# A change to a kernel

A Trainium2 kernel in Tile for eight cores. Each change is traced through the code before it is run; then its result is given, and at the end why.

## The inputs

From the reference program:

~~~python
kernel_name = 'mk_flamingo_gated_d1_seqx_r4_9f9e9b'
~~~

The reference program's inputs, by name, type and shape, before any split over the cores:

~~~text
x: bfloat16 [4, 1024, 256]
ctx_1024: bfloat16 [4, 154, 256]
g_xattn: bfloat16 [1]
g_ffn: bfloat16 [1]
L0_xattn_Wq: bfloat16 [256, 256]
L0_xattn_bq: bfloat16 [256]
L0_xattn_Wk: bfloat16 [256, 256]
L0_xattn_bk: bfloat16 [256]
L0_xattn_Wv: bfloat16 [256, 256]
L0_xattn_bv: bfloat16 [256]
L0_xattn_Wo: bfloat16 [256, 256]
L0_xattn_bo: bfloat16 [256]
L0_ffn_W1: bfloat16 [256, 1024]
L0_ffn_b1: bfloat16 [1024]
L0_ffn_A1: bfloat16 [3, 256, 8]
L0_ffn_B1: bfloat16 [3, 8, 1024]
L0_ffn_R1: bfloat16 [256, 3]
L0_ffn_W2: bfloat16 [1024, 256]
L0_ffn_b2: bfloat16 [256]
L0_ffn_A2: bfloat16 [3, 1024, 8]
L0_ffn_B2: bfloat16 [3, 8, 256]
L0_ffn_R2: bfloat16 [1024, 3]
~~~

## The kernel

This version passes the check below. Lines that stand in the diff are not repeated here, as marked.

~~~python
import numpy as np
import ml_dtypes
from concourse import bass, mybir
from concourse.libnrt import PhysicalAddress, logical_to_physical_core_id
from concourse.kernels.custom_comms.operand import get_peer_info
BF = mybir.dt.bfloat16
F32 = mybir.dt.float32
ACTF = mybir.ActivationFunctionType
ALU = mybir.AluOpType
AX = mybir.AxisListType
D = 256
T = 512
NT = 4
H = 16
HD = 16
HV = HD + 1
S = 154
S0 = 128
SR = S - S0
FF = 1024
NX = 3
RK = 8
MR = 32
NZ = NX * RK
# ... lines 25 to 31 stand in the diff
        "ctx_1024": (("core_a", "core_b"), None, None),
    }
def _tables():
    half = HD // 2
    base = (np.arange(0, HD, 2, dtype=np.float64) + 0.4 * HD) / (1.4 * HD)
    inv = 1.0 / 10000.0 ** (np.arange(half, dtype=np.float64) / half)
    def tab(pos, down, mul):
        sc = base[:, None] ** (pos[None, :] / 256.0)
        if down:
            sc = 1.0 / sc
        ang = inv[:, None] * pos[None, :]
        c = np.repeat(np.cos(ang) * sc * mul, 2, axis=0)
        s = np.repeat(np.sin(ang) * sc * mul, 2, axis=0)
        return np.stack([np.tile(c, (8, 1)), np.tile(s, (8, 1))], axis=1)
    tok = (np.arange(128)[None, :] * NT + np.arange(NT)[:, None]).reshape(-1)
    q = np.stack([tab(tok + hb * T, False, HD**-0.5) for hb in range(2)])
    k = tab(np.arange(S), True, 1.0)
    ident = np.eye(128)
    rot = np.zeros((128, 128))
    for i in range(64):
        rot[2 * i + 1, 2 * i] = -1.0
        rot[2 * i, 2 * i + 1] = 1.0
    mask = (np.arange(128)[:, None] // HD == np.arange(8)[None, :]).astype(np.float64)
    b = lambda a: np.ascontiguousarray(a).astype(ml_dtypes.bfloat16)
    return b(q.reshape(2, 128, 2 * T)), b(np.concatenate([ident, rot, mask, k.reshape(128, 2 * S)], axis=1))
def kernel(tc, ins, outs):
    nc = tc.nc
    out = outs[0]
    qtab_np, const_np = _tables()
    qtab_d = nc.inline_tensor(qtab_np, name="qtab_c")
    const_d = nc.inline_tensor(const_np, name="const_c")
    with (
        tc.sbuf_pool(name="w", bufs=1) as wp,
        tc.sbuf_pool(name="tmp", bufs=3) as tp,
        tc.psum_pool(name="sc", bufs=3) as bp,
        tc.psum_pool(name="z", bufs=1) as zp,
        tc.psum_pool(name="acc", bufs=2) as ap,
        tc.psum_pool(name="ps", bufs=2) as pp,
    ):
        warm = wp.tile([128, 256], BF, name="warm")
        nc.vector.memset(warm[:], 0.0)
        eps = wp.tile([128, 1], F32, name="eps")
        nc.vector.memset(eps[:], 1e-5)
        x_sb = wp.tile([128, NT, D], BF, name="x_sb")
        xv = ins["x"][0].rearrange("(p j) d -> p j d", j=NT)
        wn = {}
        def load_w(n):
            wn[n] = wp.tile([128, 2, D], BF, name="n" + n)
            nc.sync.dma_start(out=wn[n][:], in_=ins["L0_xattn_" + n].rearrange("(c p) e -> p c e", p=128))
        const = wp.tile([128, 264 + 2 * S], BF, name="const")
        ctx0 = wp.tile([128, D], BF, name="ctx0")
        ctx1 = wp.tile([128, D], BF, name="ctx1")
        nc.vector.memset(ctx1[:], 0.0)
        bqk = wp.tile([128, 4], BF, name="bqk")
        bv = wp.tile([128, 2], BF, name="bv")
        bo = wp.tile([128, D], BF, name="bo")
        g = wp.tile([128, 2], BF, name="g")
        qtab = wp.tile([128, 2, T], BF, name="qtab")
        w1 = wp.tile([128, 2, FF], BF, name="w1")
        w2 = wp.tile([128, 8, NW], BF, name="w2")
        a1t = wp.tile([128, NX, 2, RK], BF, name="a1t")
        r1t = wp.tile([128, 2, NX], BF, name="r1t")
        a2t = wp.tile([128, NX, 8, RK], BF, name="a2t")
        r2t = wp.tile([128, 8, NX], BF, name="r2t")
        b1a = wp.tile([128, FF], BF, name="b1a")
        b2a = wp.tile([128, D], BF, name="b2a")
        kr = wp.tile([128, H, 32], BF, name="kr")
        vaug = wp.tile([128, H, HV], BF, name="vaug")
        vrem = wp.tile([128, 4, 4, HV], BF, name="vrem")
        zg = [wp.tile([128, NT, 128], BF, name=f"zg{k}") for k in range(2)]
        with nc.allow_non_contiguous_dma(reason="small bias columns"):
            nc.gpsimd.dma_start(out=bqk[:, 0:2], in_=ins["L0_xattn_bq"].rearrange("(c p) -> p c", p=128))
            nc.gpsimd.dma_start(out=bqk[:, 2:4], in_=ins["L0_xattn_bk"].rearrange("(c p) -> p c", p=128))
        nc.gpsimd.memset(kr[:], 0.0)
        nc.gpsimd.memset(b1a[:], 0.0)
        nc.gpsimd.memset(b2a[:], 0.0)
# ... lines 108 to 122 stand in the diff
            load_w("Wo")
            nc.sync.dma_start(out=bv[:], in_=ins["L0_xattn_bv"].rearrange("(c p) -> p c", p=128))
            nc.sync.dma_start(out=bo[:], in_=ins["L0_xattn_bo"][:].partition_broadcast(128))
            nc.sync.dma_start(out=g[:, 0:1], in_=ins["g_xattn"][:].partition_broadcast(128))
            nc.sync.dma_start(out=g[:, 1:2], in_=ins["g_ffn"][:].partition_broadcast(128))
            nc.sync.dma_start(out=w1[:], in_=ins["L0_ffn_W1"].rearrange("(p c) h -> p c h", c=2))
            nc.sync.dma_start(out=a1t[:], in_=ins["L0_ffn_A1"].rearrange("e (p c) r -> p e c r", c=2))
            nc.sync.dma_start(out=r1t[:], in_=ins["L0_ffn_R1"].rearrange("(p c) e -> p c e", c=2))
            nc.sync.dma_start(out=b1a[0:NZ, :], in_=ins["L0_ffn_B1"].rearrange("e r h -> (e r) h"))
            nc.sync.dma_start(out=b1a[NZ : NZ + 1, :], in_=ins["L0_ffn_b1"][None, :])
            nc.sync.dma_start(out=w2[:, :, 0:D], in_=ins["L0_ffn_W2"].rearrange("(p c) o -> p c o", c=8))
            nc.sync.dma_start(out=a2t[:], in_=ins["L0_ffn_A2"].rearrange("e (p c) r -> p e c r", c=8))
            nc.sync.dma_start(out=r2t[:], in_=ins["L0_ffn_R2"].rearrange("(p c) e -> p c e", c=8))
            nc.sync.dma_start(out=b2a[0:NZ, :], in_=ins["L0_ffn_B2"].rearrange("e r h -> (e r) h"))
            nc.sync.dma_start(out=b2a[NZ : NZ + 1, :], in_=ins["L0_ffn_b2"][None, :])
        ident = const[:, 0:128]
        rotm = const[:, 128:256]
        mask8 = const[:, 256:264]
        ktab = const[:, 264:].rearrange("p (a s) -> p a s", a=2)
        ps = ap.tile([128, 256], F32, name="acc")
        for i in range(13):
            nc.tensor.matmul(ps[:], warm[:, 0:128], warm[:], start=True, stop=True)
        nc.gpsimd.memset(vaug[:], 1.0)
        nc.gpsimd.memset(vrem[:], 0.0)
        for i in range(4):
# ... lines 148 to 348 stand in the diff
        x1 = wp.tile([128, NT, D], BF, name="x1")
        x1T = wp.tile([128, 2, T], BF, name="x1T")
        rs2 = wp.tile([128, NT, 2], F32, name="rs2")
# ... lines 352 to 382 stand in the diff
                else:
# ... lines 384 to 450 stand in the diff
            recv = cc.sems[k]
            for arm in tc.SwitchCoreId([mybir.EngineType.Pool, mybir.EngineType.SP], n=256):
                rank = arm.logical % 8
                if rank == 0:
                    if k == 0:
                        cc.wait_entry_barrier(synchronizes=[])
                    total = 0
                    me = arm.logical
                    for r in range(1, 8):
                        src = PhysicalAddress.from_phys(
                            logical_to_physical_core_id(me + r, arm.node_id_4, trn_type="TRN2"), node_id=arm.pa.node_id
                        )
                        total += bin(get_peer_info(src, arm.pa).peer_dma_mask & mask_bits).count("1")
                    cc.wait_inc(recv, total, acquire=[every[k][:]])
                    nc.sync.dma_start(out=ov[:, 0, j0:j1, :], in_=mine[:, j0:j1, :])
                    nc.sync.dma_start(out=ov[:, 1:8, j0:j1, :], in_=every[k][:])
                else:
                    dst = PhysicalAddress.from_phys(
                        logical_to_physical_core_id(arm.logical - rank, arm.node_id_4, trn_type="TRN2"),
                        node_id=arm.pa.node_id,
                    )
                    to = get_peer_info(arm.pa, dst)
                    cc.remote_dma(
                        every[k][:, rank - 1], mine[:, j0:j1, :], remote_sem=recv,
                        pid=to.peer_pid, routing_id=to.peer_routing_id, dma_engine_mask=to.peer_dma_mask & mask_bits,
# ... lines 476 to 494 stand in the diff
~~~

## The check

Each version is built for the chip and then run in the instruction-level simulator with its race detector on. The run must end, and the outputs must be finite and agree with the reference within bounds. A version can fail by a data race, a semaphore race, a deadlock, NaN or inf, wrong values, a read of memory that it has not written, or a refusal by the build. The simulator fills memory that was never written with NaN and refuses most reads of bytes that still belong to an earlier tile. Tile gives a tile its slot at its first write; tiles of one tag take their slots in the order in which the code first writes them, while other ready work may be reordered; a deadlock over slots is found when the kernel is built.

## Change 1, to the kernel above

~~~diff
--- before.py
+++ after.py
@@ -25,7 +25,13 @@
 NW = D + NZ + NX
 QGROUPS = ((0, 1), (1, 2), (2, 4))
 PIECES = ((0, 2), (2, 3), (3, 4))
-SBLOCKS = tuple(range(4 * i, 4 * i + 4) for i in range(5))
+SC_AT = (
+    (7.3, 7.7, 8.75, 9.1, 9.45),
+    (11.1, 11.6, 12.1, 12.6, 13.1),
+    (15.0, 15.6, 16.2, 16.8, 17.4),
+    (18.2, 18.8, 19.4, 20.0, 20.6),
+)
+POST_AT = (10.9, 14.0, 18.2, 21.6)
 def input_shard_spec():
     return {
         "x": (("core_a", "core_b"), "hbm", None),
@@ -108,15 +114,14 @@
         nc.sync.dma_start(out=x_sb[:, 0:2, :], in_=xv[:, 0:2, :])
         nc.sync.dma_start(out=const[:], in_=const_d[:, :])
         load_w("Wq")
+        load_w("Wk")
         nc.sync.dma_start(out=ctx0[:], in_=ins["ctx_1024"][0, 0:S0, :])
         nc.sync.dma_start(out=ctx1[:SR, :], in_=ins["ctx_1024"][0, S0:S, :])
-        load_w("Wk")
         pid = nc.scalar.partition_id()
-        nc.scalar.dma_start(
-            out=qtab[:],
-            in_=qtab_d[bass.ds(pid % 2, 1)].rearrange("o p (a t) -> p (o a) t", a=2),
-        )
+        qsrc = qtab_d[bass.ds(pid % 2, 1)].rearrange("o p (a t) -> p (o a) t", a=2)
+        nc.scalar.dma_start(out=qtab[:, :, 0:256], in_=qsrc[:, :, 0:256])
         nc.scalar.preload_act_table_set("natural_log_exp_and_others")
+        nc.scalar.dma_start(out=qtab[:, :, 256:512], in_=qsrc[:, :, 256:512])
         with nc.allow_non_contiguous_dma(reason="small weights"):
             load_w("Wv")
             nc.sync.dma_start(out=x_sb[:, 2:4, :], in_=xv[:, 2:4, :])
@@ -148,201 +153,213 @@
             nc.gpsimd.memset(vrem[32 * i : 32 * i + SR, :, i, HD:], 1.0)
         maskm = wp.tile([128, 8, S0], BF, name="maskm")
         nc.gpsimd.tensor_copy(maskm[:], mask8.unsqueeze(2).to_broadcast([128, 8, S0]))
-        def stats(src, tag, n):
+        steps = []
+        def step(t, fn, *args):
+            steps.append((t, len(steps), fn, args))
+        tl = {}
+        def copy_act(dst, src):
+            nc.scalar.copy(dst, src)
+        def copy_dve(dst, src):
+            nc.vector.tensor_copy(dst, src)
+        xn = wp.tile([128, NT, D], BF, name="xn")
+        xnT = wp.tile([128, 2, T], BF, name="xnT")
+        qx = wp.tile([128, 2, T], BF, name="qx")
+        def bn(src, tag, n):
             st = tp.tile([128, n, 6], F32, name="st" + tag)
             mv = tp.tile([128, n, 2], F32, name="mv" + tag)
-            lv = tp.tile([128, n], F32, name="lv" + tag)
             for j in range(n):
                 nc.vector.bn_stats(st[:, j, :], src[:, j, :])
                 nc.vector.bn_aggr(mv[:, j, :], st[:, j, :])
+            return mv
+        def logvar(mv, tag, n):
+            lv = tp.tile([128, n], F32, name="lv" + tag)
             nc.scalar.activation(lv[:], mv[:, :, 1], ACTF.Ln, bias=eps[:])
-            return mv, lv
-        def layernorm(src, dst, j0, j1):
+            return lv
+        def ln_stats(j0, j1):
+            tl["mv", j0] = bn(x_sb[:, j0:j1, :], "1", j1 - j0)
+        def ln_rstd(j0, j1):
+            lv = logvar(tl["mv", j0], "1", j1 - j0)
+            rs = tl["rs", j0] = tp.tile([128, j1 - j0], F32, name="rs")
+            nc.scalar.activation(rs[:], lv[:], ACTF.Exp, scale=-0.5)
+        def ln_apply(j0, j1):
+            mv, rs = tl["mv", j0], tl["rs", j0]
+            for j in range(j1 - j0):
+                nc.vector.tensor_scalar(
+                    xn[:, j0 + j, :], x_sb[:, j0 + j, :], mv[:, j, 0:1], rs[:, j : j + 1], ALU.subtract, ALU.mult
+                )
+        def tr_tokens(key, src, strided, j0, j1):
             n = j1 - j0
-            mv, lv = stats(src[:, j0:j1, :], "1", n)
-            rs = tp.tile([128, n], F32, name="rs")
-            nc.scalar.activation(rs[:], lv[:], ACTF.Exp, scale=-0.5)
-            for j in range(n):
-                nc.vector.tensor_scalar(
-                    dst[:, j0 + j, :], src[:, j0 + j, :], mv[:, j, 0:1], rs[:, j : j + 1], ALU.subtract, ALU.mult
-                )
-        def transpose_tokens(src, dst, strided, j0, j1, copy):
-            n = j1 - j0
-            ps = pp.tile([128, 2, n, 128], BF, name="ps")
+            ps = tl[key] = pp.tile([128, 2, n, 128], BF, name="ps")
             for c in range(2):
                 for j in range(n):
                     cols = src[:, j0 + j, c::2] if strided else src[:, j0 + j, c * 128 : (c + 1) * 128]
                     nc.tensor.transpose(ps[:, c, j, :], cols, ident)
-            copy(dst[:, :, j0 * 128 : j1 * 128], ps[:].rearrange("p c j t -> p c (j t)"))
-        xn = wp.tile([128, NT, D], BF, name="xn")
-        xnT = wp.tile([128, 2, T], BF, name="xnT")
-        qx = wp.tile([128, 2, T], BF, name="qx")
-        wqkT = {}
-        def transpose_qk(n, copies):
-            w = wp.tile([128, 2, 2, 256], BF, name=n + "T")
-            for c in range(2):
-                ps = bp.tile([128, 2, 256], F32, name="sc")
+        def tr_copy(key, dst, j0, j1, copy):
+            copy(dst[:, :, j0 * 128 : j1 * 128], tl[key][:].rearrange("p c j t -> p c (j t)"))
+        wqkT = {n: wp.tile([128, 2, 2, 256], BF, name=n + "T") for n in ("Wq", "Wk")}
+        wvT = wp.tile([128, 2, D], BF, name="wvT")
+        woT = wp.tile([128, 2, D], BF, name="woT")
+        def tr_qk(n, c):
+            ps = tl[n, c] = bp.tile([128, 2, 256], F32, name="sc")
+            for fc in range(2):
+                nc.tensor.matmul(ps[:, fc, :], wn[n][:, fc, c::2], const[:, 0:256], start=True, stop=True)
+        def tr_vo(n):
+            ps = tl[n] = ap.tile([128, 2, D], F32, name="acc")
+            for c in range(2):
                 for fc in range(2):
-                    nc.tensor.matmul(ps[:, fc, :], wn[n][:, fc, c::2], const[:, 0:256], start=True, stop=True)
-                copies[c](w[:, c], ps[:])
-            wqkT[n] = w
-        def qproj(j0, j1, act=(), eng=None):
+                    src = wn[n][:, fc, c::2] if n == "Wv" else wn[n][:, fc, c * 128 : (c + 1) * 128]
+                    nc.tensor.matmul(ps[:, c, fc * 128 : (fc + 1) * 128], src, ident, start=True, stop=True)
+        bcol = wp.tile([128, 2, 4], F32, name="bcol")
+        def bias_cols():
+            ps = tl["bcol"] = ap.tile([128, 2, 4], F32, name="acc")
+            nc.tensor.matmul(ps[:, 0, :], ident, bqk[:], start=True, stop=True)
+            nc.tensor.matmul(ps[:, 1, :], rotm, bqk[:], start=True, stop=True)
+        def q_mm(j0, j1, fc):
             c0, c1 = j0 * 128, j1 * 128
-            n = c1 - c0
-            qt = tp.tile([128, 2, 2, n], BF, name="qt")
-            for fc in range(2):
-                ps = pp.tile([128, 2, n], F32, name="ps")
+            ps = tl["q", j0, fc] = pp.tile([128, 2, c1 - c0], F32, name="ps")
+            for r in range(2):
+                for c in range(2):
+                    nc.tensor.matmul(
+                        ps[:, r, :], wqkT["Wq"][:, c, fc, r * 128 : (r + 1) * 128], xnT[:, c, c0:c1],
+                        start=(c == 0), stop=(c == 1),
+                    )
+        def q_bias_act(j0, j1, fc):
+            qt = tl["qt", j0, fc] = tp.tile([128, 2, (j1 - j0) * 128], BF, name="qt")
+            for r in range(2):
+                nc.scalar.activation(qt[:, r, :], tl["q", j0, fc][:, r, :], ACTF.Identity, bias=bcol[:, r, fc : fc + 1])
+        def q_rope(j0, j1, fc, dve):
+            c0, c1 = j0 * 128, j1 * 128
+            if dve:
+                qt = tp.tile([128, 2, c1 - c0], BF, name="qt")
                 for r in range(2):
-                    for c in range(2):
-                        nc.tensor.matmul(
-                            ps[:, r, :], wqkT["Wq"][:, c, fc, r * 128 : (r + 1) * 128], xnT[:, c, c0:c1],
-                            start=(c == 0), stop=(c == 1),
-                        )
-                for r in range(2):
-                    if fc in act:
-                        nc.scalar.activation(qt[:, fc, r, :], ps[:, r, :], ACTF.Identity, bias=bcol[:, r, fc : fc + 1])
-                    else:
-                        nc.vector.scalar_tensor_tensor(
-                            qt[:, fc, r, :], ps[:, r, :], bcol[:, r, fc : fc + 1], qtab[:, r, c0:c1], ALU.add, ALU.mult
-                        )
-                if fc in act:
-                    nc.vector.tensor_tensor(qt[:, fc], qt[:, fc], qtab[:, :, c0:c1], ALU.mult)
-                (eng or nc.vector).tensor_tensor(qx[:, fc, c0:c1], qt[:, fc, 0, :], qt[:, fc, 1, :], ALU.add)
-        layernorm(x_sb, xn, *QGROUPS[0])
-        transpose_qk("Wq", (nc.scalar.copy, nc.scalar.copy))
-        transpose_tokens(xn, xnT, True, *QGROUPS[0], nc.vector.tensor_copy)
-        bcol = wp.tile([128, 2, 4], F32, name="bcol")
+                    nc.vector.scalar_tensor_tensor(
+                        qt[:, r, :], tl["q", j0, fc][:, r, :], bcol[:, r, fc : fc + 1], qtab[:, r, c0:c1], ALU.add, ALU.mult
+                    )
+            else:
+                qt = tl["qt", j0, fc]
+                nc.vector.tensor_tensor(qt[:], qt[:], qtab[:, :, c0:c1], ALU.mult)
+            nc.vector.tensor_tensor(qx[:, fc, c0:c1], qt[:, 0, :], qt[:, 1, :], ALU.add)
         cT = wp.tile([128, 2, 2, 128], BF, name="cT")
-        ps = pp.tile([128, 2, 2, 128], BF, name="ps")
-        for c in range(2):
-            nc.tensor.transpose(ps[:, c, 0, :], ctx0[:, c::2], ident)
-            nc.tensor.transpose(ps[:, c, 1, :], ctx1[:, c::2], ident)
-        nc.vector.tensor_copy(cT[:, :, 0, :], ps[:, :, 0, :])
-        nc.vector.tensor_copy(
-            cT[:, :, 1, :].rearrange("p c (i s) -> p c i s", i=4),
-            ps[:, :, 1, 0:32].unsqueeze(2).to_broadcast([128, 2, 4, 32]),
-        )
-        transpose_qk("Wk", (nc.vector.tensor_copy, nc.scalar.copy))
-        ps = ap.tile([128, 2, 4], F32, name="acc")
-        nc.tensor.matmul(ps[:, 0, :], ident, bqk[:], start=True, stop=True)
-        nc.tensor.matmul(ps[:, 1, :], rotm, bqk[:], start=True, stop=True)
-        nc.vector.tensor_copy(bcol[:], ps[:])
         cTf = cT[:].rearrange("p c a s -> p c (a s)")
         kt = wp.tile([128, 2, 2, S], BF, name="kt")
         kx = wp.tile([128, 2, S], BF, name="kx")
         kblk = wp.tile([128, H, S0], BF, name="kblk")
-        def kproj(fc):
-            ps = bp.tile([128, 2, S], F32, name="sc")
+        def ctx_tr():
+            ps = tl["ctx"] = pp.tile([128, 2, 2, 128], BF, name="ps")
+            for c in range(2):
+                nc.tensor.transpose(ps[:, c, 0, :], ctx0[:, c::2], ident)
+                nc.tensor.transpose(ps[:, c, 1, :], ctx1[:, c::2], ident)
+        def ctx_copy():
+            ps = tl["ctx"]
+            nc.vector.tensor_copy(cT[:, :, 0, :], ps[:, :, 0, :])
+            nc.vector.tensor_copy(
+                cT[:, :, 1, :].rearrange("p c (i s) -> p c i s", i=4),
+                ps[:, :, 1, 0:32].unsqueeze(2).to_broadcast([128, 2, 4, 32]),
+            )
+        def k_mm(fc):
+            ps = tl["k", fc] = bp.tile([128, 2, S], F32, name="sc")
             for r in range(2):
                 for c in range(2):
                     nc.tensor.matmul(
                         ps[:, r, :], wqkT["Wk"][:, c, fc, r * 128 : (r + 1) * 128], cTf[:, c, 0:S],
                         start=(c == 0), stop=(c == 1),
                     )
+        def k_bias(fc):
             for r in range(2):
-                nc.scalar.activation(kt[:, fc, r, :], ps[:, r, :], ACTF.Identity, bias=bcol[:, r, 2 + fc : 3 + fc])
+                nc.scalar.activation(
+                    kt[:, fc, r, :], tl["k", fc][:, r, :], ACTF.Identity, bias=bcol[:, r, 2 + fc : 3 + fc]
+                )
+        def k_rope(fc):
             nc.vector.tensor_tensor(kt[:, fc], kt[:, fc], ktab, ALU.mult)
             nc.vector.tensor_tensor(kx[:, fc, :], kt[:, fc, 0, :], kt[:, fc, 1, :], ALU.add)
-        def kmask(fc, i):
+        def k_mask(fc, i):
             nc.vector.tensor_tensor(
                 kblk[:, fc * 8 + i * 4 : fc * 8 + i * 4 + 4, :],
                 kx[:, fc, 0:S0].unsqueeze(1).to_broadcast([128, 4, S0]), maskm[:, i * 4 : i * 4 + 4, :], ALU.mult,
             )
-        P = [[None] * 20 for _ in range(NT)]
-        def scores_exp(j):
-            c0, c1 = j * 128, j * 128 + 128
-            for rng in SBLOCKS:
-                ps = bp.tile([128, len(rng), 128], F32, name="sc")
-                p = tp.tile([128, len(rng), 128], BF, name="p", bufs=15)
-                for k, b in enumerate(rng):
-                    if b < H:
-                        lhs, fc = kblk[:, b, :], b // 8
-                    else:
-                        i = b - H
-                        lhs, fc = kr[:, 4 * i : 4 * i + 4, :].rearrange("p h s -> p (h s)"), i // 2
-                    nc.tensor.matmul(ps[:, k, :], lhs, qx[:, fc, c0:c1], start=True, stop=True)
-                    P[j][b] = p[:, k, :]
-                nc.scalar.activation(p[:], ps[:], ACTF.Exp)
-                yield
-        def prep(j0, j1, act, eng):
-            layernorm(x_sb, xn, j0, j1)
-            transpose_tokens(xn, xnT, True, j0, j1, nc.vector.tensor_copy)
-            qproj(j0, j1, act, eng)
-        sc = scores_exp(0)
-        kproj(0)
-        qproj(*QGROUPS[0], (1,))
-        kmask(0, 0)
-        kproj(1)
-        next(sc)
-        kmask(0, 1)
-        next(sc)
-        kmask(1, 0)
-        next(sc)
-        kmask(1, 1)
-        nc.vector.tensor_tensor(
-            kr[:].rearrange("p (c h) s -> p c h s", c=2)[:, :, :, 0:SR],
-            kx[:, :, S0:].unsqueeze(2).to_broadcast([128, 2, 8, SR]),
-            maskm[:, :, 0:SR].unsqueeze(1).to_broadcast([128, 2, 8, SR]),
-            ALU.mult,
-        )
-        next(sc)
-        next(sc)
-        prep(*QGROUPS[1], (), nc.vector)
-        wvT = wp.tile([128, 2, D], BF, name="wvT")
-        woT = wp.tile([128, 2, D], BF, name="woT")
+        def k_rem():
+            nc.vector.tensor_tensor(
+                kr[:].rearrange("p (c h) s -> p c h s", c=2)[:, :, :, 0:SR],
+                kx[:, :, S0:].unsqueeze(2).to_broadcast([128, 2, 8, SR]),
+                maskm[:, :, 0:SR].unsqueeze(1).to_broadcast([128, 2, 8, SR]),
+                ALU.mult,
+            )
         v1 = wp.tile([128, D], BF, name="v1")
-        def transpose_vo(n, w, copy):
-            ps = ap.tile([128, 2, D], F32, name="acc")
-            for c in range(2):
-                for fc in range(2):
-                    src = wn[n][:, fc, c::2] if n == "Wv" else wn[n][:, fc, c * 128 : (c + 1) * 128]
-                    nc.tensor.matmul(ps[:, c, fc * 128 : (fc + 1) * 128], src, ident, start=True, stop=True)
-            copy(w[:], ps[:])
-        transpose_vo("Wv", wvT, nc.scalar.copy)
-        ps = ap.tile([128, 2, D], F32, name="acc")
-        for i in range(2):
-            for c in range(2):
-                nc.tensor.matmul(ps[:, i, :], cT[:, c, i, :], wvT[:, c, :], start=(c == 0), stop=(c == 1))
-        nc.scalar.copy(vaug[:, :, 0:HD], ps[:, 0, :].rearrange("p (h d) -> p h d", h=H))
-        nc.scalar.copy(v1[:], ps[:, 1, :])
-        for k in range(4):
-            nc.gpsimd.tensor_copy(
-                vrem[32 * k : 32 * k + 32, :, k, 0:HD],
-                v1[32 * k : 32 * k + 32, :].rearrange("p (g i d) -> p g i d", g=4, i=4)[:, :, k, :],
-            )
-        prep(*QGROUPS[2], (), nc.gpsimd)
-        transpose_vo("Wo", woT, nc.scalar.copy)
+        def v_mm():
+            ps = tl["v"] = ap.tile([128, 2, D], F32, name="acc")
+            for i in range(2):
+                for c in range(2):
+                    nc.tensor.matmul(ps[:, i, :], cT[:, c, i, :], wvT[:, c, :], start=(c == 0), stop=(c == 1))
+        def v_copy(i):
+            if i == 0:
+                nc.scalar.copy(vaug[:, :, 0:HD], tl["v"][:, 0, :].rearrange("p (h d) -> p h d", h=H))
+            else:
+                nc.scalar.copy(v1[:], tl["v"][:, 1, :])
+                for k in range(4):
+                    nc.gpsimd.tensor_copy(
+                        vrem[32 * k : 32 * k + 32, :, k, 0:HD],
+                        v1[32 * k : 32 * k + 32, :].rearrange("p (g i d) -> p g i d", g=4, i=4)[:, :, k, :],
+                    )
         bvr = wp.tile([128, 2, 128], BF, name="bvr")
-        nc.gpsimd.tensor_copy(bvr[:], bv[:].unsqueeze(2).to_broadcast([128, 2, 128]))
-        ps = ap.tile([128, D], F32, name="acc")
-        for fc in range(2):
-            nc.tensor.matmul(ps[:], bvr[:, fc, :], woT[:, fc, :], start=(fc == 0), stop=(fc == 1))
         crow = wp.tile([128, D], BF, name="crow")
-        nc.vector.tensor_tensor(crow[:], ps[:], bo[:], ALU.add)
-        for z in zg:
-            nc.gpsimd.memset(z[:], 0.0)
+        def crow_mm():
+            nc.gpsimd.tensor_copy(bvr[:], bv[:].unsqueeze(2).to_broadcast([128, 2, 128]))
+            ps = tl["crow"] = ap.tile([128, D], F32, name="acc")
+            for fc in range(2):
+                nc.tensor.matmul(ps[:], bvr[:, fc, :], woT[:, fc, :], start=(fc == 0), stop=(fc == 1))
+        def crow_add():
+            nc.vector.tensor_tensor(crow[:], tl["crow"][:], bo[:], ALU.add)
+        tg = wp.tile([128, 2], F32, name="tg")
+        def tanh_exp():
+            nc.scalar.activation(tg[:], g[:], ACTF.Exp, scale=2.0)
+        def tanh_rest():
+            nc.vector.tensor_scalar(tg[:], tg[:], 1.0, None, ALU.add)
+            nc.vector.reciprocal(tg[:], tg[:])
+            nc.vector.tensor_scalar(tg[:], tg[:], -2.0, 1.0, ALU.mult, ALU.add)
         nones = wp.tile([128, 128], BF, name="nones")
-        nc.gpsimd.memset(nones[:], -1.0)
-        for q in range(2):
-            ps = ap.tile([128, 512], F32, name="acc")
-            for c in range(2):
-                nc.tensor.matmul(ps[:], nones[:], w1[:, c, q * 512 : (q + 1) * 512], start=(c == 0), stop=(c == 1))
-            nc.scalar.copy(b1a[MR : MR + 1, q * 512 : (q + 1) * 512], ps[MR : MR + 1, :])
         ar1 = wp.tile([128, 2, NZ + NX], BF, name="ar1")
         ar1r = wp.tile([128, 2, NZ + NX], BF, name="ar1r")
-        nc.gpsimd.tensor_scalar(
-            ar1r[:, :, 0:NZ].rearrange("p c (e r) -> p e c r", e=NX), a1t[:], 1.0 / RK, None, ALU.mult
-        )
-        nc.gpsimd.tensor_copy(ar1r[:, :, NZ:], r1t[:])
-        ps = ap.tile([128, NZ + NX], F32, name="acc")
-        for c in range(2):
-            nc.tensor.matmul(ps[:], nones[:], ar1r[:, c, :], start=(c == 0), stop=(c == 1))
-        for c in range(2):
-            nc.vector.scalar_tensor_tensor(ar1[:, c, :], ps[:], 1.0 / D, ar1r[:, c, :], ALU.mult, ALU.add)
-        nc.gpsimd.tensor_scalar(
-            w2[:, :, D : D + NZ].rearrange("p c (e r) -> p e c r", e=NX), a2t[:], 1.0 / RK, None, ALU.mult
-        )
-        nc.gpsimd.tensor_copy(w2[:, :, D + NZ :], r2t[:])
+        def pool_ffn():
+            nc.gpsimd.memset(nones[:], -1.0)
+            for z in zg:
+                nc.gpsimd.memset(z[:], 0.0)
+            nc.gpsimd.tensor_scalar(
+                ar1r[:, :, 0:NZ].rearrange("p c (e r) -> p e c r", e=NX), a1t[:], 1.0 / RK, None, ALU.mult
+            )
+            nc.gpsimd.tensor_copy(ar1r[:, :, NZ:], r1t[:])
+            nc.gpsimd.tensor_scalar(
+                w2[:, :, D : D + NZ].rearrange("p c (e r) -> p e c r", e=NX), a2t[:], 1.0 / RK, None, ALU.mult
+            )
+            nc.gpsimd.tensor_copy(w2[:, :, D + NZ :], r2t[:])
+        def w1_sum(q):
+            ps = tl["w1s", q] = ap.tile([128, 512], F32, name="acc")
+            for c in range(2):
+                nc.tensor.matmul(ps[:], nones[:], w1[:, c, q * 512 : (q + 1) * 512], start=(c == 0), stop=(c == 1))
+        def w1_sum_copy(q):
+            nc.scalar.copy(b1a[MR : MR + 1, q * 512 : (q + 1) * 512], tl["w1s", q][MR : MR + 1, :])
+        def ar_sum():
+            ps = tl["ars"] = ap.tile([128, NZ + NX], F32, name="acc")
+            for c in range(2):
+                nc.tensor.matmul(ps[:], nones[:], ar1r[:, c, :], start=(c == 0), stop=(c == 1))
+        def ar_centre():
+            for c in range(2):
+                nc.vector.scalar_tensor_tensor(ar1[:, c, :], tl["ars"][:], 1.0 / D, ar1r[:, c, :], ALU.mult, ALU.add)
+        P = [[None] * 20 for _ in range(NT)]
+        def scores(j, q):
+            c0, c1 = j * 128, j * 128 + 128
+            ps = tl["s", j, q] = bp.tile([128, 4, 128], F32, name="sc")
+            for k in range(4):
+                if q < 4:
+                    b = 4 * q + k
+                    lhs, fc = kblk[:, b, :], b // 8
+                else:
+                    lhs, fc = kr[:, 4 * k : 4 * k + 4, :].rearrange("p h s -> p (h s)"), k // 2
+                nc.tensor.matmul(ps[:, k, :], lhs, qx[:, fc, c0:c1], start=True, stop=True)
+        def exps(j, q):
+            p = tp.tile([128, 4, 128], BF, name="p", bufs=20)
+            nc.scalar.activation(p[:], tl["s", j, q][:], ACTF.Exp)
+            for k in range(4):
+                P[j][4 * q + k] = p[:, k, :]
         at = wp.tile([128, NT, D], BF, name="at")
         rc = wp.tile([128, NT, H], F32, name="rc")
         aT = wp.tile([128, 2, T], BF, name="aT")
@@ -352,31 +369,8 @@
         zT = wp.tile([128, 2, NT, 128], BF, name="zT")
         hT = wp.tile([128, 8, T], BF, name="hT")
         mine = wp.tile([128, NT, D], BF, name="mine")
-        tg = wp.tile([128, 2], F32, name="tg")
-        nc.scalar.activation(tg[:], g[:], ACTF.Exp, scale=2.0)
-        nc.vector.tensor_scalar(tg[:], tg[:], 1.0, None, ALU.add)
-        nc.vector.reciprocal(tg[:], tg[:])
-        nc.vector.tensor_scalar(tg[:], tg[:], -2.0, 1.0, ALU.mult, ALU.add)
-        def gates(zl, l, j):
-            nm = tp.tile([128, 1], F32, name="nm")
-            ge = tp.tile([128, NX], F32, name="ge")
-            gs = tp.tile([128, 1], F32, name="gs")
-            nc.vector.tensor_reduce(nm[:], zl[:, NZ:], AX.X, ALU.max, negate=True)
-            nc.vector.tensor_tensor(nm[:], nm[:], rs2[:, j, 0:1], ALU.mult)
-            nc.scalar.activation(ge[:], zl[:, NZ:], ACTF.Exp, bias=nm[:], scale=rs2[:, j, 0:1], accum_out=gs[:])
-            nc.vector.reciprocal(gs[:], gs[:])
-            nc.vector.scalar_tensor_tensor(
-                zg[l][:, j, 0:NZ].rearrange("p (e r) -> p e r", e=NX),
-                zl[:, 0:NZ].rearrange("p (e r) -> p e r", e=NX),
-                gs[:], ge[:].unsqueeze(2).to_broadcast([128, NX, RK]), ALU.mult, ALU.mult,
-            )
-        def gates_t(l, j):
-            pz = pp.tile([128, 128], BF, name="ps")
-            nc.tensor.transpose(pz[:], zg[l][:, j, :], ident)
-            nc.vector.tensor_copy(zT[:, l, j, :], pz[:])
-        def post(j):
-            t0, t1 = j * 128, j * 128 + 128
-            ps = ap.tile([128, H * HV], F32, name="acc")
+        def av_mm(j):
+            ps = tl["av", j] = ap.tile([128, H * HV], F32, name="acc")
             for b in range(20):
                 if b < H:
                     o, rhs = ps[:, b * HV : (b + 1) * HV], vaug[:, b, :]
@@ -384,67 +378,182 @@
                     i = b - H
                     o, rhs = ps[:, i * 4 * HV : (i + 1) * 4 * HV], vrem[:, i].rearrange("p h d -> p (h d)")
                 nc.tensor.matmul(o, P[j][b], rhs, start=(b == 0), stop=(b >= H), skip_group_check=True)
-            psv = ps[:].rearrange("p (h d) -> p h d", h=H)
+        def av_norm(j):
+            psv = tl["av", j][:].rearrange("p (h d) -> p h d", h=H)
             nc.vector.reciprocal(rc[:, j, :].unsqueeze(2), psv[:, :, HD:])
             nc.vector.tensor_tensor(
                 at[:, j, :].rearrange("p (h d) -> p h d", h=H), psv[:, :, 0:HD],
                 rc[:, j, :].unsqueeze(2).to_broadcast([128, H, HD]), ALU.mult,
             )
-            yield
-            transpose_tokens(at, aT, False, j, j + 1, nc.scalar.copy)
-            yield
-            ps = pp.tile([128, D], F32, name="ps")
+        def wo_mm(j):
+            ps = tl["wo", j] = pp.tile([128, D], F32, name="ps")
             nc.tensor.matmul(ps[:], ident, crow[:], start=True, stop=False)
             for fc in range(2):
-                nc.tensor.matmul(ps[:], aT[:, fc, t0:t1], woT[:, fc, :], start=False, stop=(fc == 1))
-            nc.vector.scalar_tensor_tensor(x1[:, j, :], ps[:], tg[:, 0:1], x_sb[:, j, :], ALU.mult, ALU.add)
-            yield
-            transpose_tokens(x1, x1T, True, j, j + 1, nc.scalar.copy)
-            mv, lv = stats(x1[:, j : j + 1, :], "2", 1)
+                nc.tensor.matmul(ps[:], aT[:, fc, j * 128 : j * 128 + 128], woT[:, fc, :], start=False, stop=(fc == 1))
+        def residual(j):
+            nc.vector.scalar_tensor_tensor(x1[:, j, :], tl["wo", j][:], tg[:, 0:1], x_sb[:, j, :], ALU.mult, ALU.add)
+        def stats2(j):
+            tl["mv2", j] = bn(x1[:, j : j + 1, :], "2", 1)
+        def scales2(j):
+            mv = tl["mv2", j]
+            lv = logvar(mv, "2", 1)
             nc.scalar.activation(rs2[:, j, 0:1], lv[:], ACTF.Exp, scale=-0.5)
             for z in zg:
                 nc.scalar.activation(z[:, j, NZ : NZ + 1], lv[:], ACTF.Exp, scale=0.5)
             nc.gpsimd.tensor_copy(zg[0][:, j, MR : MR + 1], mv[:, 0, 0:1])
             nc.gpsimd.tensor_tensor(rs2[:, j, 1:2], rs2[:, j, 0:1], tg[:, 1:2], ALU.mult)
-            yield
-            psz = zp.tile([128, NZ + NX], F32, name="z")
-            for c in range(2):
-                nc.tensor.matmul(psz[:], x1T[:, c, t0:t1], ar1[:, c, :], start=(c == 0), stop=(c == 1))
-            gates(psz[:], 0, j)
-            hs = []
-            for q in range(2):
-                ps = bp.tile([128, 4, 128], F32, name="sc")
-                hs.append(ps)
-                for k in range(4):
-                    for c in range(2):
-                        nc.tensor.matmul(
-                            ps[:, k, :], w1[:, c, 4 * q + k :: 8], x1T[:, c, t0:t1], start=(k == 0 and c == 0), stop=False,
-                            skip_group_check=True,
-                        )
-            yield
-            gates_t(0, j)
-            for q in range(2):
-                for k in range(4):
+        def z1_mm(j):
+            ps = tl["z", 0, j] = zp.tile([128, NZ + NX], F32, name="z")
+            for c in range(2):
+                nc.tensor.matmul(ps[:], x1T[:, c, j * 128 : j * 128 + 128], ar1[:, c, :], start=(c == 0), stop=(c == 1))
+        def gate_max(l, j):
+            z = tl["z", l, j]
+            nm = tl["nm", l, j] = tp.tile([128, 1], F32, name="nm")
+            nc.vector.tensor_reduce(nm[:], z[:, NZ:], AX.X, ALU.max, negate=True)
+            nc.vector.tensor_tensor(nm[:], nm[:], rs2[:, j, 0:1], ALU.mult)
+        def gate_exp(l, j):
+            ge = tl["ge", l, j] = tp.tile([128, NX], F32, name="ge")
+            gs = tl["gs", l, j] = tp.tile([128, 1], F32, name="gs")
+            nc.scalar.activation(
+                ge[:], tl["z", l, j][:, NZ:], ACTF.Exp, bias=tl["nm", l, j][:], scale=rs2[:, j, 0:1], accum_out=gs[:]
+            )
+        def gate_mul(l, j):
+            z, ge, gs = tl["z", l, j], tl["ge", l, j], tl["gs", l, j]
+            nc.vector.reciprocal(gs[:], gs[:])
+            nc.vector.scalar_tensor_tensor(
+                zg[l][:, j, 0:NZ].rearrange("p (e r) -> p e r", e=NX),
+                z[:, 0:NZ].rearrange("p (e r) -> p e r", e=NX),
+                gs[:], ge[:].unsqueeze(2).to_broadcast([128, NX, RK]), ALU.mult, ALU.mult,
+            )
+        def gate_tr(l, j):
+            ps = tl["zT", l, j] = pp.tile([128, 128], BF, name="ps")
+            nc.tensor.transpose(ps[:], zg[l][:, j, :], ident)
+        def gate_copy(l, j):
+            nc.vector.tensor_copy(zT[:, l, j, :], tl["zT", l, j][:])
+        def w1_mm(j, q):
+            ps = tl["h", j, q] = bp.tile([128, 4, 128], F32, name="sc")
+            for k in range(4):
+                for c in range(2):
                     nc.tensor.matmul(
-                        hs[q][:, k, :], b1a[:, 4 * q + k :: 8], zT[:, 0, j, :], start=False, stop=True, skip_group_check=True
-                    )
-                if q:
-                    nc.vector.tensor_scalar(hT[:, 4 * q : 4 * q + 4, t0:t1], hs[q][:], 0.0, None, ALU.max)
-                else:
-                    nc.scalar.activation(hT[:, 4 * q : 4 * q + 4, t0:t1], hs[q][:], ACTF.Relu)
-            yield
-            psz = zp.tile([128, NZ + NX], F32, name="z")
-            for c8 in range(8):
-                nc.tensor.matmul(psz[:], hT[:, c8, t0:t1], w2[:, c8, D:NW], start=(c8 == 0), stop=(c8 == 7))
-            gates(psz[:], 1, j)
-            ps = ap.tile([128, D], F32, name="acc")
-            for c8 in range(8):
-                nc.tensor.matmul(ps[:], hT[:, c8, t0:t1], w2[:, c8, 0:D], start=(c8 == 0), stop=False)
-            yield
-            gates_t(1, j)
-            nc.tensor.matmul(ps[:], zT[:, 1, j, :], b2a[:], start=False, stop=True)
-            nc.vector.scalar_tensor_tensor(mine[:, j, :], ps[:], rs2[:, j, 1:2], x1[:, j, :], ALU.mult, ALU.add)
-            yield
+                        ps[:, k, :], w1[:, c, 4 * q + k :: 8], x1T[:, c, j * 128 : j * 128 + 128],
+                        start=(k == 0 and c == 0), stop=False, skip_group_check=True,
+                    )
+        def b1_mm(j, q):
+            ps = tl["h", j, q]
+            for k in range(4):
+                nc.tensor.matmul(
+                    ps[:, k, :], b1a[:, 4 * q + k :: 8], zT[:, 0, j, :], start=False, stop=True, skip_group_check=True
+                )
+        def relu(j, q):
+            dst = hT[:, 4 * q : 4 * q + 4, j * 128 : j * 128 + 128]
+            if q:
+                nc.vector.tensor_scalar(dst, tl["h", j, q][:], 0.0, None, ALU.max)
+            else:
+                nc.scalar.activation(dst, tl["h", j, q][:], ACTF.Relu)
+        def z2_mm(j, q):
+            if q == 0:
+                tl["z", 1, j] = zp.tile([128, NZ + NX], F32, name="z")
+            for c8 in range(4 * q, 4 * q + 4):
+                nc.tensor.matmul(
+                    tl["z", 1, j][:], hT[:, c8, j * 128 : j * 128 + 128], w2[:, c8, D:NW], start=(c8 == 0), stop=(c8 == 7)
+                )
+        def w2_mm(j, q):
+            if q == 0:
+                tl["y", j] = ap.tile([128, D], F32, name="acc")
+            for c8 in range(4 * q, 4 * q + 4):
+                nc.tensor.matmul(
+                    tl["y", j][:], hT[:, c8, j * 128 : j * 128 + 128], w2[:, c8, 0:D], start=(c8 == 0), stop=False
+                )
+        def b2_mm(j):
+            nc.tensor.matmul(tl["y", j][:], zT[:, 1, j, :], b2a[:], start=False, stop=True)
+        def final(j):
+            nc.vector.scalar_tensor_tensor(mine[:, j, :], tl["y", j][:], rs2[:, j, 1:2], x1[:, j, :], ALU.mult, ALU.add)
+        def post(j, s):
+            step(s, av_mm, j)
+            step(s + 0.60, av_norm, j)
+            step(s + 1.40, tr_tokens, ("aT", j), at, False, j, j + 1)
+            step(s + 1.70, tr_copy, ("aT", j), aT, j, j + 1, copy_act)
+            step(s + 2.15, wo_mm, j)
+            step(s + 2.60, residual, j)
+            step(s + 3.05, stats2, j)
+            step(s + 3.10, tr_tokens, ("x1T", j), x1, True, j, j + 1)
+            step(s + 3.40, tr_copy, ("x1T", j), x1T, j, j + 1, copy_act)
+            step(s + 3.60, scales2, j)
+            step(s + 3.75, z1_mm, j)
+            step(s + 4.00, gate_max, 0, j)
+            step(s + 4.20, gate_exp, 0, j)
+            step(s + 4.55, w1_mm, j, 0)
+            step(s + 4.60, gate_mul, 0, j)
+            step(s + 5.10, gate_tr, 0, j)
+            step(s + 5.15, w1_mm, j, 1)
+            step(s + 5.30, gate_copy, 0, j)
+            step(s + 5.65, b1_mm, j, 0)
+            step(s + 5.90, relu, j, 0)
+            step(s + 5.92, b1_mm, j, 1)
+            step(s + 6.20, relu, j, 1)
+            step(s + 6.60, z2_mm, j, 0)
+            step(s + 6.65, w2_mm, j, 0)
+            step(s + 6.95, z2_mm, j, 1)
+            step(s + 7.10, w2_mm, j, 1)
+            step(s + 7.20, gate_max, 1, j)
+            step(s + 7.45, gate_exp, 1, j)
+            step(s + 7.80, gate_mul, 1, j)
+            step(s + 8.15, gate_tr, 1, j)
+            step(s + 8.35, gate_copy, 1, j)
+            step(s + 8.60, b2_mm, j)
+            step(s + 8.75, final, j)
+        for t, (j0, j1) in zip((2.60, 3.30, 11.5), QGROUPS):
+            step(t, ln_stats, j0, j1)
+        for t, (j0, j1) in zip((3.30, 3.85, 12.3), QGROUPS):
+            step(t, ln_rstd, j0, j1)
+        for t, (j0, j1) in zip((3.60, 9.40, 12.5), QGROUPS):
+            step(t, ln_apply, j0, j1)
+        for t, (j0, j1) in zip((4.20, 9.70, 13.0), QGROUPS):
+            step(t, tr_tokens, ("xnT", j0), xn, True, j0, j1)
+            step(t + 0.2, tr_copy, ("xnT", j0), xnT, j0, j1, copy_dve)
+        for t, n, c, cp in ((3.4, "Wq", 0, copy_act), (3.8, "Wq", 1, copy_act), (4.5, "Wk", 0, copy_dve), (4.7, "Wk", 1, copy_act)):
+            step(t, tr_qk, n, c)
+            step(t + 0.4, lambda n, c, cp: cp(wqkT[n][:, c], tl[n, c][:]), n, c, cp)
+        step(4.30, bias_cols)
+        step(4.65, lambda: nc.vector.tensor_copy(bcol[:], tl["bcol"][:]))
+        step(4.80, ctx_tr)
+        step(5.30, ctx_copy)
+        for t, (j0, j1), act in ((5.2, QGROUPS[0], (1,)), (10.1, QGROUPS[1], (1,)), (13.6, QGROUPS[2], ())):
+            for fc in range(2):
+                step(t + 0.1 * fc, q_mm, j0, j1, fc)
+                if fc in act:
+                    step(t + 0.3, q_bias_act, j0, j1, fc)
+                step({0: 5.9, 1: 10.4, 2: 14.0}[j0] + (1.0 if j0 == 2 else 1.75 - 1.05 * (j0 == 1)) * fc, q_rope, j0, j1, fc, fc not in act)
+        for fc in range(2):
+            step(5.9 + 0.3 * fc, k_mm, fc)
+            step(6.0 + 0.55 * fc, k_bias, fc)
+            step(6.6 + 1.4 * fc, k_rope, fc)
+            for i in range(2):
+                step((6.95, 7.3, 8.4, 8.75)[2 * fc + i], k_mask, fc, i)
+        step(9.1, k_rem)
+        step(6.5, tr_vo, "Wv")
+        step(7.1, lambda: copy_act(wvT[:], tl["Wv"][:]))
+        step(7.65, v_mm)
+        step(8.2, v_copy, 0)
+        step(8.5, v_copy, 1)
+        step(9.3, tr_vo, "Wo")
+        step(9.9, lambda: copy_act(woT[:], tl["Wo"][:]))
+        step(10.5, crow_mm)
+        step(11.4, crow_add)
+        step(9.0, tanh_exp)
+        step(10.0, tanh_rest)
+        step(5.0, pool_ffn)
+        for q in range(2):
+            step(10.7 + 0.6 * q, w1_sum, q)
+            step(11.6 + 0.6 * q, w1_sum_copy, q)
+        step(12.0, ar_sum)
+        step(12.2, ar_centre)
+        for j, times in enumerate(SC_AT):
+            for q, t in enumerate(times):
+                step(t, scores, j, q)
+                step(t + 0.3, exps, j, q)
+        for j, t in enumerate(POST_AT):
+            post(j, t)
         every = [wp.tile([128, 7, j1 - j0, D], BF, name=f"every{k}") for k, (j0, j1) in enumerate(PIECES)]
         ov = out.rearrange("b (hh p j) d -> p (b hh) j d", p=128, j=NT)
         def send(cc, k, j0, j1):
@@ -476,19 +585,10 @@
                     )
         mask_bits = 0xFFFF
         with tc.collective(replica_groups=[list(range(8))], shared_outs=[e[:] for e in every], sems=len(PIECES)) as cc:
-            steps = []
-            posts = [post(j) for j in range(NT)]
-            for j in range(NT):
-                if j >= 1:
-                    sc = scores_exp(j)
-                    steps += [(3 * (j - 1) + 0.5 * k, 0, sc) for k in range(5)]
-                steps += [(3 * j + k, 1, posts[j]) for k in range(8)]
-            left = sorted(range(len(steps)), key=lambda i: steps[i][:2])
-            for i in left:
-                next(steps[i][2])
-                if steps[i][2] in posts:
-                    j = posts.index(steps[i][2])
-                    if steps[i][0] == 3 * j + 7:
+            with tc.manual_schedule(engines={mybir.EngineType.PE, mybir.EngineType.Activation, mybir.EngineType.DVE}):
+                for t, _, fn, args in sorted(steps, key=lambda st: st[:2]):
+                    fn(*args)
+                    if fn is final:
                         for k, (j0, j1) in enumerate(PIECES):
-                            if j1 == j + 1:
+                            if j1 == args[0] + 1:
                                 send(cc, k, j0, j1)
~~~

### Trace

1. Hunks in order.
 - Header: `SBLOCKS` goes; `SC_AT` and `POST_AT = (10.9, 14.0, 18.2, 21.6)` come in as time keys.
 - DMA: `load_w("Wk")` moves up, and the `qtab` load is split into columns 0:256 and 256:512.
 - Prologue: the inline LN, transposes, projections and V work become functions queued by `step(t, fn, *args)`, with tiles passed through `tl`. Tags touched include `sc` (3 PSUM slots), `acc` (2), `ps` (2), `z` (1), and SBUF tags `qt`, `rs`, `lv`, `mv`, `p` (bufs 15 to 20).
 - Post: the generator of stages becomes about 32 steps at offsets from s, and the z and y matmuls are cut in halves (`z2_mm(j, q)`, `w2_mm(j, q)`).
 - Driver: the steps are sorted by time and issued under `tc.manual_schedule(engines={PE, Activation, DVE})`. `send` is called after `final`.

2. DMA hunk. Do the two `qtab` halves cover every reader? Readers take `qtab[:, r, c0:c1]` with c0:c1 of 0:128, 128:256 and 256:512. The halves meet at 256, so each byte is written once, under that name, before its first read in code.

3. Does any step read a `tl` key or buffer before its writer in sorted order?
 - Group 0: `ln_stats` 2.60, `ln_rstd` 3.30, `ln_apply` 3.60, transpose 4.20, copy 4.4, `q_mm` 5.2 and 5.3.
 - Wq copies land at 3.8 and 4.2, and `bcol` at 4.65, before `q_bias_act` at 5.5 and the rope at 5.9.
 - K side: `k_mm` 5.9 and 6.2, `k_bias` 6.0 and 6.55, `k_rope` 6.6 and 8.0, `k_mask` 6.95, 7.3, 8.4, 8.75, `k_rem` 9.1. Scores(0,q) run at 7.3, 7.7, 8.75, 9.1, 9.45, each after its mask; the second `qx` half is written at 7.65, before 8.75.
 - `wvT` 7.1 precedes `v_mm` 7.65. `tanh_rest` 10.0 precedes `residual(0)` at 13.5.
 - Group 2 ropes fall at 14.0 and 15.0. Scores(2,0) shares time 15.0, but reads only fc 0, written at 14.0.
 No key is missing.

4. Tag `sc`, 3 slots. Around j=0 the tiles are: scores(2,0) 15.0 to 15.3, h(0,0) 15.45 to 16.80, scores(2,1) 15.6 to 15.9, h(0,1) 16.05 to 17.10, scores(2,2) 16.2 to 16.5, scores(2,3) 16.8 to 17.1. The peak is three, for instance h(0,0), h(0,1) and scores(2,2) at 16.2. For j=1: h(1,0) 18.55 to 19.90, h(1,1) 19.15 to 20.20, scores(3,2) 19.4 to 19.7; three again. The tag fits, with `b1_mm` on PE never behind a write that lacks a slot.

5. Tag `acc`, 2 slots. Here the count does exceed the slots: crow lives 10.5 to 11.4, w1s(0) 10.7 to 11.6, and av(0) is first written at 10.9. Is that a cycle? `av_mm(0)` holds PE until a slot frees. `crow_add` is on DVE at 11.4, and the DVE step before it after 10.9 is the rope at 11.1, fed by `q_bias_act` at 10.4 and `q_mm` at 10.2. None of that needs PE work after 10.9, so crow frees.
 Next, w1s(1) at 11.3 finds av(0) and w1s(0). `av_norm(0)` at 11.5 needs only `av_mm(0)`, so that frees too. Later pairs such as y(0) 17.55 to 19.65 with av(2) 18.2 to 18.8 hold two. It stalls but does not lock.

6. Tag `ps`, 2 slots. q(2,0) and q(2,1) start at 13.6 and 13.7 and are read at 14.0 and 15.0. The x1T(0) transpose at 14.0 needs a slot; the rope at 14.0 on DVE frees q(2,0), behind `residual(0)` 13.5 and `stats2(0)` 13.95, whose PE inputs are earlier. Later pairs, gate_tr(1,0) 19.05 and gate_tr(0,1) 19.1, hold two. This tag closes.

7. Tag `z`, 1 slot: `tc.psum_pool(name="z", bufs=1)`. Both `z1_mm` and `z2_mm(j, 0)` take a tile named `z`. Offsets: `step(s + 3.75, z1_mm, j)`, last reader `gate_mul(0, j)` at s+4.60; `step(s + 6.60, z2_mm, j, 0)`, `step(s + 6.95, z2_mm, j, 1)`, last reader `gate_mul(1, j)` at s+7.80.
 - j=0, s=10.9: first tile 14.65 to 15.50. Second tile: first write 17.50, second half of the matmuls 17.85, `gate_max` 18.10, `gate_exp` 18.35, `gate_mul` 18.70.
 - j=1, s=14.0: first tile's first write is 17.75.
 So z(0,1) is first written between the two halves of z(1,0).

8. Is that overlap only a stall, as in step 5? The sorted PE order there is: `z2_mm(0, 0)` 17.50 (c8 0 to 3, start on c8 0), `w2_mm(0, 0)` 17.55, `z1_mm(1)` 17.75, `z2_mm(0, 1)` 17.85 (c8 4 to 7, stop on c8 7). `z1_mm(1)` needs the sole slot. That slot is held by z(1,0) until all its accessors are done, and one of them is `z2_mm(0, 1)`, on PE itself and behind `z1_mm(1)`. The gate reads at 18.10 to 18.70 need those matmuls too.
 PE is named in `manual_schedule`, so its instructions keep the written order and `z2_mm(0, 1)` may not be lifted past. `z1_mm(1)` waits for the release, and the release waits for an instruction queued after `z1_mm(1)`. That is a closed cycle with no engine outside it able to break it.

9. Could something else let the slot go? The replaced generator issued all eight c8 matmuls of the second z together with its `gates`, so no other z tile could be first written between two accumulating halves. Now the halves stand apart, with j=1's first z in the gap of 0.35. Nor can z(0,1) take another bank: its pool has one slot, and the pools' 3+1+2+2 slots are the eight PSUM banks that the Trainium skill's page on PSUM counts.

10. Other pairs of the z tag, briefly. j=1 second tile: 20.60 to 21.80; j=2 (s=18.2) first tile 21.95, after it. j=2 second: 24.80 to 26.00; j=3 (s=21.6) first 25.35. That is another overlap, but `z2_mm(2, 1)` at 25.15 comes before 25.35 on PE, and the gate steps up to 26.00 need only that, so this one merely stalls. The j=0 / j=1 pair is the one that closes.

11. Remaining places. `p` has 20 slots; each token tile uses five, and `av_mm` frees them, with scores(3) ending at 20.9 and av(2) at 18.2, so it does not bind. The new operands in the halves are the same slices as before, `hT` and `w2[:, c8, D:NW]`, bf16 into fp32 PSUM, which PE may write. `send` follows `final(1)`, `final(2)` and `final(3)`, matching `PIECES` ends 2, 3 and 4.

12. Weighing: the acc and ps stalls resolve. The z cycle is certain on every schedule that keeps the written PE order, and it is met while slots are assigned during the build, before any data is simulated. The forecast is a deadlock over the single `z` slot, between `z1_mm(1)` at 17.75 and `z2_mm(0, 1)` at 17.85.

Verdict before the run: it deadlocks (chance of passing: 4 in 100).

### Result

The version deadlocked.

~~~text
concourse.bass_interp.DeadlockException: Deadlock detected!
Tile z_687 (needed by I-688, InstMatmult from kernel.py::408) is waiting for a slot of tag 'z' (without tag= or offset=, a tile's tag is its name) of pool 'z' (bufs=1); all of that tag's slots are held by z_668.
If the tiles on a line above must be live at the same time, raise bufs= for their tag or give some of them another tag.
Core 0, ins I-689, InstMatmult from kernel.py::408 deadlocked waiting for instruction I-688, InstMatmult from kernel.py::408 to start in instruction I-689
Core 0, ins I-690, InstMatmult from kernel.py::457 deadlocked waiting for instruction I-689, InstMatmult from kernel.py::408 to start in instruction I-690
Core 0, ins I-691, InstMatmult from kernel.py::457 deadlocked waiting for instruction I-690, InstMatmult from kernel.py::457 to start in instruction I-691
Core 0, ins I-692, InstMatmult from kernel.py::457 deadlocked waiting for instruction I-691, InstMatmult from kernel.py::457 to start in instruction I-692
Core 0, ins I-694, InstMatmult from kernel.py::464 deadlocked waiting for instruction I-693, InstMatmult from kernel.py::457 to start in instruction I-694
Core 0, ins I-695, InstMatmult from kernel.py::464 deadlocked waiting for instruction I-694, InstMatmult from kernel.py::464 to start in instruction I-695
Core 0, ins I-696, InstMatmult from kernel.py::464 deadlocked waiting for instruction I-695, InstMatmult from kernel.py::464 to start in instruction I-696
Core 0, ins I-699, InstTensorReduce from kernel.py::412 deadlocked waiting for instruction I-689, InstMatmult from kernels/tile_
~~~

## Trying a fix

Steps 7 and 8 hold: z_668 is z(1,0), z_687 is z(0,1), I-688 and I-689 (line 408) are z1_mm(1), I-690 onward (line 457) z2_mm(0,1). Step 10's pair also locks: gate_max(0,3) at 25.60 precedes gate_mul(1,2) at 26.00 on DVE. Starts over 4.05 apart cure both.

~~~diff
--- before.py
+++ after.py
@@ -32,5 +32,5 @@
     (18.2, 18.8, 19.4, 20.0, 20.6),
 )
-POST_AT = (10.9, 14.0, 18.2, 21.6)
+POST_AT = (10.9, 15.0, 19.1, 23.2)
 def input_shard_spec():
     return {
~~~

With starts 4.1 apart, each z tile ends before the next begins: 18.70 then 18.75, 22.80 then 22.85, 26.90 then 26.95. Moving posts shifts other tags. Recounted, sc peaks at three, with h(1,0), h(1,1) and scores(3,3); after 15.0, acc and ps hold at most two. The earlier acc stall at 10.9 resolves, and p has exactly 20 tiles. The remaining risk is a hidden fault in the collective code. Chance of passing: 86 in 100.

The patched version passed the check.

The run confirms that starts of 15.0, 19.1 and 23.2 leave no deadlock, and that the collective passes with them; the patched version was not run on a chip. The patch cures the fault. It gives up some overlap: the posts for j=1 to 3 are keyed 1.0, 0.9 and 1.6 later. The `z` offsets inside `post` are another place to mend. The second cycle was never run alone, so it rests on the code.

## Why change 1 failed

A slot of a Tile tag is freed only when every accessor of its tile is done, and the run's chain of waits shows that a listed engine keeps its written order. With one slot, no use of a tile may therefore stand behind the next tile's first write, nor behind anything that depends on that write, such as a reader of the next tile. The earlier kernel had `bufs=1` as well, but each second z tile's eight matmuls and its `gates` were issued in one stage.

On a chip. The build stops while the instructions are being ordered, so no program exists and nothing reaches a chip.

The trace in hindsight. Steps 7 and 8 decided it, with the right pair and times. Step 10 is false where it says "the gate steps up to 26.00 need only that, so this one merely stalls": DVE has `gate_max(0, 3)` ahead of `gate_mul(1, 2)`. Step 9 names only the split matmuls, yet joined halves would not have sufficed: for j=0 and j=1, `gate_max(0, 1)` at 18.00 also stands on DVE ahead of `gate_mul(1, 0)` at 18.70. In the patched version each z tile's last read has an earlier key than the next tile's first write, so neither form of the cycle is left. The passing run also shows that the tags cleared in steps 4 to 6 do not deadlock at the new starts.

To carry over. When a kernel is moved to a hand-timed order on in-order engines, list each tag's live intervals against its slots. Where they exceed the slots, check that nothing needed for the release stands behind the waiting write, or behind anything that depends on that write, on any listed engine.
